# A change to a kernel

A Trainium2 kernel in raw Bass. Each change is traced through the code before it is run; then its result is given, and at the end why.

## The inputs

From the reference program:

~~~python
kernel_name = 'mk_seq_postln_d1_jaxref_r4_55e439'
~~~

The reference program's inputs, by name, type and shape:

~~~text
L0_attn_x: float32 [2, 2048, 256]
L0_attn_Wq: float32 [1024, 256]
L0_attn_Wk: float32 [1024, 256]
L0_attn_Wv: float32 [256, 256]
L0_attn_Wdl: float32 [192, 256]
L0_attn_Wdt: float32 [16, 256]
L0_attn_Wout: float32 [256, 256]
L0_attn_A_log: float32 [16]
L0_attn_dt_bias: float32 [16]
L0_attn_Lp: float32 [16, 12]
L0_attn_ln_g: float32 [256]
L0_attn_ln_b: float32 [256]
L0_ffn_wf: float32 [256, 256]
L0_ffn_uf: float32 [256, 256]
L0_ffn_bf: float32 [256]
L0_ffn_wi: float32 [256, 256]
L0_ffn_ui: float32 [256, 256]
L0_ffn_bi: float32 [256]
L0_ffn_wc: float32 [256, 256]
L0_ffn_uc: float32 [256, 256]
L0_ffn_bc: float32 [256]
L0_ffn_wo: float32 [256, 256]
L0_ffn_uo: float32 [256, 256]
L0_ffn_bo: float32 [256]
L0_ffn_in_c: float32 [256]
~~~

## The kernel

This version passes the check below. Parts that the changes do not touch are left out, as marked.

~~~python
import numpy as np
import concourse.bass as bass
from concourse import mybir
from contextlib import ExitStack
P = 128
F32 = mybir.dt.float32
F32R = mybir.dt.float32r
ALU = mybir.AluOpType
ACT = mybir.ActivationFunctionType
AX = mybir.AxisListType
H = 16
LV = 12
NL = LV + 1
NT = 4096
NC = NT // P
CB = 16
NSG = NC // 2
# ... lines 18 to 22 left out
C_TRI, C_ONE, C_ID = 0, 128, 256
C_M8, C_EPS, C_HALF, C_AT, C_CT = 384, 416, 417, 418, 930
C_END = 1442
# ... lines 26 to 28 left out
def bc(ap, axis, n):
    shape = list(ap.shape)
    shape.insert(axis, n)
    return ap.unsqueeze(axis).broadcast_to(shape)
STEPS = range(-3, NG + 13)
# ... lines 34 to 40 stand in the diff
    return out
def project_jobs(s):
    sg, j = (s + 9) // 8, (s + 9) % 8
    return [(sg, j)] if 1 <= sg < NSG else []
def chunk_at(s, d):
    return (s - d) // 4 if s >= d and (s - d) % 4 == 0 and (s - d) // 4 < NC else None
def split_x_at(s):
    return (s + 13) // 8 if s % 8 == 3 and 2 <= (s + 13) // 8 < NSG else None
def misc_jobs(s):
    out = []
    if 0 <= s < NG:
        ci, cc = s // 4, (s // 4) % CB
        if s % 4 == 0:
            out += [("keys", ci, 0), ("keys", ci, 1)]
        if s % 4 == 1 and cc:
            out += [("inter", ci, 0), ("inter", ci, 1)]
        if s % 4 == 2 and cc < CB - 1:
            out += [("state", ci, 0)]
# ... lines 59 to 75 stand in the diff
        def o(k):
            return ("o", 4 * blk - 4 + k) if 4 * blk - 4 + k >= 0 and blk + k // 4 > 0 else None
# ... lines 78 to 92 left out
    n = s - FIRST_FFN + 1
    return UNITS[n:] if s == STEPS[-1] else UNITS[n:n + 1]
# ... lines 95 to 100 stand in the diff
            return ctx.enter_context(nc.semaphore(name))
        banks = [ctx.enter_context(nc.psum_tensor(f"bank{i}", [P, 512], F32)) for i in range(8)]
        XP, YB, MB = banks[1:5], banks[5], banks[6:8]
# ... lines 104 to 110 stand in the diff
        fvs = sb("fvs", [P, 8])
        yt = sb("yt", [P, 256])
        oo = sb("oo", [P, 256])
        x1 = sb("x1", [P, 256])
# ... lines 115 to 128 left out
        def sb1(name, shape, dt=F32):
            return first.enter_context(nc.sbuf_tensor(name, shape, dt))
        xH, xL = [[sb1(f"{n}{i}", [P, 2, 256], F32R) for i in range(2)] for n in ("xH", "xL")]
        QT = [sb1(f"QT{i}", [P, 8, 256]) for i in range(2)]
        KT = [sb1(f"KT{i}", [P, 8, 256]) for i in range(2)]
        Kt = sb1("Kt", [P, 1024])
        V = [sb1(f"V{i}", [P, 2, 384]) for i in range(3)]
        Vw = [sb1(f"Vw{i}", [P, 2, 256]) for i in range(2)]
        pre = sb1("pre", [P, 2, 208])
        t1, t2, t3, t4 = [sb1(f"t{i}", [P, 2, 208]) for i in range(1, 5)]
        ll = sb1("ll", [P, 2, 208])
        eA = sb1("eA", [P, H])
        ng = sb1("ng", [P, 2, 4, 32])
        cgt = sb1("cgt", [P, 320])
# ... lines 143 to 158 stand in the diff
        c1 = [sb(f"c1{i}", [P, 2, 512]) for i in range(2)]
        c1H, c1L, c2H, c2L = [[sb(f"{n}{i}", [P, 2, 512], F32R) for i in range(2)] for n in ("c1H", "c1L", "c2H", "c2L")]
        cu = [sb(f"cu{i}", [P, 256]) for i in range(2)]
        hh = [sb(f"hh{i}", [P, 512]) for i in range(2)]
        st3 = sb("st3", [P, 4, 6])
        ident = cs[:, C_ID:C_ID + 128]
# ... lines 165 to 168 left out
        def kt(ap):
            return ap.rearrange("(k p) n -> p k n", p=P)
        xv = x.rearrange("(n p) d -> p n d", p=P)
        ov = out.rearrange("(t n p) d -> p t n d", t=2, p=P)
# ... lines 173 to 196 stand in the diff
        g_xl, g_sp, g_vw = sem("g_xl"), sem("g_sp"), sem("g_vw")
        g_own, g_wl, g_at, g_prod, g_ng = [sem(n) for n in ("g_own", "g_wl", "g_at", "g_prod", "g_ng")]
        g_rs1, g_x1, g_rs2 = sem("g_rs1"), sem("g_x1"), sem("g_rs2")
        g_wf, g_c0, g_c1l, g_c2l, g_hh, g_rs3 = [sem(n) for n in ("g_wf", "g_c0", "g_c1l", "g_c2l", "g_hh", "g_rs3")]
        m_free = [sem("m_free0"), sem("m_free1")]
        def wcol(n, mt=None):
            return slice(256 * n + 128 * mt, 256 * n + 128 * mt + 128) if mt is not None else slice(256 * n, 256 * n + 256)
        block = ctx.enter_context(nc.Block())
        @block.sync
        def _(e):
# ... lines 207 to 213 stand in the diff
            for i in (0, 2, 1, 3):
                for k in range(2):
                    c = slice(512 * i, 512 * i + 512)
                    e.dma_start(w0[k][:, c], kt(wqk)[:, k, c]).then_inc(l_wq[i], 16)
# ... lines 218 to 253 stand in the diff
                return e.matmul(o, a, b, start=start, stop=stop)
            def tr(o, i):
                return e.transpose(o, i, ident)
# ... lines 257 to 260 left out
            def exponents(ci):
                b = ci % 2
                e.wait_ge(d_ct, ci + 1)
                e.wait_ge(g_at, ci + 1)
                if ci:
                    e.wait_ge(d_w, 4 * ci)
# ... lines 267 to 273 left out
            def scores(ci, u):
                c, b = ci % 2, (ci // 2) % 2
                e.wait_ge(a_e, 4 * ci + 2 * u + 2)
# ... lines 277 to 281 left out
            def weigh(ci, u):
                sg, c = ci // 2, ci % 2
                e.wait_ge(d_w, 4 * ci + 2 * u + 2)
                if u == 0:
                    m, n = MISC["tok", sg, c]
                    e.wait_ge(m_free[m], n + 1)
                    if ci:
# ... lines 289 to 308 stand in the diff
                    e.wait_ge(a_qk, 8 * (ci // 2) + 8)
                for n in range(2):
                    m, u = MISC["keys", ci, n]
                    if u:
                        e.wait_ge(m_free[m], u)
                    for q in range(4):
                        t = tr(MB[m][:, 128 * q:128 * q + 128], KT[b][:, 4 * n + q, 128 * c:128 * c + 128])
# ... lines 316 to 336 stand in the diff
                e.wait_ge(m_free[m], u)
                km, ku = MISC["keys", ci, 0]
                e.wait_ge(m_free[km], ku + 1)
                km, ku = MISC["keys", ci, 1]
                e.wait_ge(m_free[km], ku + 1)
                e.wait_ge(g_vw, sg + 1)
                for q in range(8):
# ... lines 344 to 354 stand in the diff
                    t = mm(YB[:, 256:512], yt[:, 128 * k:128 * k + 128], wo[:, k, :], k == 0, k == 1)
                t.then_inc(p_op, 1)
            def decays(sg):
                m, u = MISC["cgt", sg, 0]
                e.wait_ge(d_gg, sg + 1)
                e.wait_ge(m_free[m], u)
# ... lines 361 to 367 left out
            def first_tokens():
                e.wait_ge(l_xt[0], 16)
# ... lines 370 to 375 left out
            def first_project(j):
                q = j % 2 == 0
                Q, m0 = banks[5 * (j % 2)], j if q else 8 + j - 1
# ... lines 379 to 389 left out
            def tokens(sg):
                b = sg % 2
                e.wait_ge(g_xl, sg)
                if sg == 1:
                    e.wait_ge(d_wl, 1)
                for c in range(2):
                    m, u = MISC["tok", sg, c]
                    if u:
                        e.wait_ge(m_free[m], u)
                    t = slice(128 * c, 128 * c + 128)
                    for k in range(2):
                        y = mm3(MB[m][:, 0:464], xH[b][:, k, t], xL[b][:, k, t], wtH[:, k, :], wtL[:, k, :], k == 0, k == 1)
                    y.then_inc(p_tok, 1)
            def project(sg, j):
                b, Q, q = sg % 2, banks[0], j % 2 == 0
                m0 = j if q else 8 + j - 1
# ... lines 406 to 485 left out
                first_project(j)
            e.wait_ge(l_cst, 16)
# ... lines 488 to 493 stand in the diff
                    exponents(ci)
                if (c1 := chunk_at(s, 4)) is not None:
                    weigh(c1, 0)
                if 0 <= ci < NC:
                    if n == 0:
                        keys(ci)
                    if n == 1:
                        scores(ci, 0)
                        if ci in INTER:
                            inter(ci)
                    if n == 2:
                        scores(ci, 1)
                        if ci in STATE:
# ... lines 507 to 519 stand in the diff
                    if j == 0:
                        tokens(sg)
# ... lines 522 to 531 left out
        def _(e):
            def act(o, i, f, **kw):
# ... lines 534 to 543 stand in the diff
                for k in range(2):
                    act(wH[:, k, c], w0[k][:, c], ACT.Copy).then_inc(a_wh, 1)
            def project(sg, j):
                n = 5 * (j % 2) if sg == 0 else 0
                b, q = sg % 2, j % 2 == 0
                m0 = j if q else 8 + j - 1
                src = banks[n][:, :].rearrange("p (m t) -> p m t", m=2)
                e.wait_ge(p_proj, 8 * sg + j + 1)
# ... lines 552 to 556 left out
                if q:
                    act(QT[b][:, m0:m0 + 2, :], src, ACT.Copy, scale=0.125).then_inc(a_qk, 1)
                else:
                    act(KT[b][:, m0 - 8:m0 - 6, :], src, ACT.Copy).then_inc(a_qk, 1)
            def tokens(sg, j):
                b = sg % 2
                if j == 0:
                    for c in range(2):
                        m, u = MISC["tok", sg, c]
                        e.wait_ge(d_pre, 2 * sg + c + 1)
                        if sg < 3 and c == 0:
                            e.wait_ge(g_v0, sg + 1)
                        if sg >= 3 and c == 0:
                            e.wait_ge(p_y, 4 * (sg - 3) + 4)
                        for u in range(2):
                            v = act(V[sg % 3][:, c, 192 * u:192 * u + 192].rearrange("p (n o d) -> p o n d", n=4, o=3)[:, 0:3:2],
                                    MB[m][:, 128 * u:128 * u + 128].rearrange("p (o n d) -> p o n d", o=2, n=4), ACT.Copy)
                        v.then_inc(m_free[m], 1)
                if j == 1:
                    e.wait_ge(d_abs, sg + 1)
                    act(t2[:, :, :], t1[:, :, :], ACT.Exp, scale=-1.0).then_inc(a_u, 1)
                    e.wait_ge(a_u, sg + 1)
                    act(t3[:, :, :], t2[:, :, :], ACT.Ln, bias=1.0).then_inc(a_l1, 1)
                    e.wait_ge(a_l1, sg + 1)
                    act(t4[:, :, :], t3[:, :, :], ACT.Exp, scale=-1.0).then_inc(a_lw, 1)
                if j == 8:
                    e.wait_ge(d_tm, sg + 1)
                    act(t2[:, :, :], t1[:, :, :], ACT.Ln).then_inc(a_ln, 1)
                if j == 4:
                    e.wait_ge(d_ll, sg + 1)
# ... lines 587 to 602 stand in the diff
                    e.wait_ge(d_w, 4 * ci)
                for q in range(4):
                    act(E[:, :, 32 * q:32 * q + 32], XP[q][:, :].rearrange("p (h t) -> p h t", h=H), ACT.Exp).then_inc(a_e, 1)
            def keys(ci):
                for n in range(2):
                    m, u = MISC["keys", ci, n]
                    e.wait_ge(p_kt, 2 * ci + n + 1)
# ... lines 610 to 627 stand in the diff
                    e.wait_ge(p_turn, 2 * TURN[blk, t] + k + 1)
                    if blk >= 2 and k == 0:
                        e.wait_ge(p_o, 2 * (4 * (blk - 2) + 4))
                    act(yH[t][i][:, k, :], banks[4 + k][:, :], ACT.Copy).then_inc(a_yh, 1)
# ... lines 632 to 664 left out
            act(eA[:, :], bv[:, B_AL:B_AL + H], ACT.Exp).then_inc(a_ea, 1)
            e.wait_ge(d_lp, 1)
            act(wtH[:, :, :], wt0, ACT.Copy).then_inc(a_wh, 1)
# ... lines 668 to 680 left out
            project(0, 5)
# ... lines 682 to 687 stand in the diff
                if (sg := split_x_at(s)) is not None:
                    split_x(sg)
                if 0 <= s - NG + 8 < 8:
# ... lines 691 to 698 stand in the diff
                    project(sg, j)
                for sg, j in token_jobs(s):
                    tokens(sg, j)
                for u in units_at(s):
# ... lines 703 to 706 left out
                    elif u[1] < 16:
                        outputs(u[1])
# ... lines 709 to 714 stand in the diff
                return e.scalar_tensor_tensor(out=o, in0=a, scalar=s, in1=b, op0=op0, op1=op1)
            def split_wq(i, n):
                c = slice(512 * i, 512 * i + 512)
                for k in range(2):
                    e.wait_ge(a_wh, 2 + 2 * n + k)
                    tt(wL[:, k, c], w0[k][:, c], wH[:, k, c], ALU.subtract).then_inc(d_wl, 1)
            def first_softplus():
                nonlocal made
                e.wait_ge(a_lw, 1)
                for a in (1.0, -1.0):
                    e.tensor_scalar(t1[:, :, :], (t2 if a > 0 else t1)[:, :, :], a, None, ALU.add).then_inc(d_own, 1)
                    made += 1
                    e.wait_ge(d_own, made)
                tt(t1[:, :, :], t1[:, :, :], t2[:, :, :], ALU.subtract).then_inc(d_own, 1)
                made += 1
                e.wait_ge(d_own, made)
                tt(t4[:, :, :], t4[:, :, :], t1[:, :, :], ALU.mult).then_inc(d_own, 1)
                made += 1
                e.wait_ge(d_own, made)
                tt(t3[:, :, :], t3[:, :, :], t4[:, :, :], ALU.subtract).then_inc(d_own, 1)
                made += 1
                e.wait_ge(d_own, made)
            def weights(ci, u):
                e.wait_ge(p_sc, 2 * ci + u + 1)
# ... lines 739 to 798 stand in the diff
                if ci % 2 == 0:
                    e.wait_ge(l_x[ci // 2], 16)
                tt(oo[:, :], YB[:, 256:512], xs[:, ci, :], ALU.add).then_inc(d_oo, 1)
                e.wait_ge(d_oo, ci + 1)
                e.bn_stats(st1[:, :], oo[:, :]).then_inc(d_own, 1)
                made += 1
                e.wait_ge(d_own, made)
                e.bn_aggr(mv1[:, :], st1[:, :]).then_inc(d_mv1, 1)
            def normalise(ci):
# ... lines 808 to 813 left out
                stt(oo[:, :], oo[:, :], mv1[:, 0:1], bv[:, B_G:B_G + 256], ALU.subtract, ALU.mult).then_inc(d_own, 1)
                made += 1
                e.wait_ge(d_own, made)
                stt(oo[:, :], oo[:, :], rs1[:, 0:1], bv[:, B_B:B_B + 256], ALU.mult, ALU.add).then_inc(d_nn, 1)
# ... lines 818 to 827 left out
            def tokens(sg, j):
# ... lines 829 to 838 left out
                if j == 8:
# ... lines 840 to 844 left out
                    e.wait_ge(d_own, made)
# ... lines 846 to 848 left out
                    tt(ng[:, :, :, 0:H], bc(sp4[:, :, :, LV], 2, 4), eA[:, :].unsqueeze(1).unsqueeze(1).broadcast_to([P, 2, 4, H]),
                       ALU.mult).then_inc(d_gg, 1)
                    e.tensor_scalar(t1[:, :, :], t3[:, :, :], TINY, None, ALU.max).then_inc(d_tm, 1)
                    e.tensor_scalar(t4[:, :, :], pre[:, :, :], LN2_64, 0.0, ALU.add, ALU.min).then_inc(d_own, 1)
                    made += 1
                if j == 3:
# ... lines 855 to 859 left out
                    e.tensor_copy(cgt[:, :], MB[m][:, 0:320]).then_inc(m_free[m], 1)
                if j == 4:
                    m, u = MISC["cgt", sg, 0]
                    cg = cgt[:, 0:32].rearrange("p (c h) -> p c h", c=2)
# ... lines 864 to 896 stand in the diff
                e.wait_ge(p_x, NC)
                e.wait_ge(p_b0, 1)
                d0, d1 = [t[:, :].rearrange("p (n t) -> p n t", t=128) for t in (hh[0], cu[0])]
                tt(d0, banks[0][:, :].rearrange("p (n t) -> p n t", t=128), bc(ident, 1, 4), ALU.mult).then_inc(d_own, 1)
                tt(d1, banks[1][:, 0:256].rearrange("p (n t) -> p n t", t=128), bc(ident, 1, 2), ALU.mult).then_inc(d_own, 1)
                made += 2
                bv0 = b0[:, :, :].rearrange("p m n -> p n m")
                e.wait_ge(d_own, made)
                e.tensor_reduce(bv0[:, 0:2, :], d0.rearrange("p (n m) t -> p n m t", m=2), AX.X, ALU.add).then_inc(d_own, 1)
                e.tensor_reduce(bv0[:, 2:3, :], d1.rearrange("p (n m) t -> p n m t", m=2), AX.X, ALU.add).then_inc(d_own, 1)
                made += 2
                e.wait_ge(d_own, made)
                b0f = b0[:, :, :].rearrange("p m n -> p (m n)")
                tt(b0f, b0f, fvs[:, 0:6], ALU.add).then_inc(d_b0, 1)
# ... lines 911 to 959 left out
            def out_norm(n):
                nonlocal made
                e.wait_ge(g_rs3, n + 1)
                e.tensor_scalar(xs[:, n, :], xs[:, n, :], mv3[:, n, 0:1], rs3[:, n:n + 1], ALU.subtract,
                                ALU.mult).then_inc(d_own, 1)
                made += 1
                n += 16
                e.tensor_scalar(xs[:, n, :], xs[:, n, :], mv3[:, n, 0:1], rs3[:, n:n + 1], ALU.subtract,
                                ALU.mult).then_inc(d_out, 1)
            e.wait_ge(l_wt, 16)
            e.wait_ge(l_bv, 16)
            tt(wt0[:, :, 256:464], wt0[:, :, 256:464], bc(bv[:, B_LP:B_LP + 208], 1, 2), ALU.mult).then_inc(d_lp, 1)
# ... lines 972 to 974 left out
            tt(wtL[:, :, :], wt0, wtH[:, :, :], ALU.subtract).then_inc(d_wl, 1)
# ... lines 976 to 978 left out
            tokens(0, 3)
            tokens(0, 4)
# ... lines 981 to 988 stand in the diff
                    first_bias()
# ... lines 990 to 1007 left out
                if (ci := chunk_at(s, 8)) is not None:
                    normalise(ci)
                if (ci := chunk_at(s, 9)) is not None:
# ... lines 1011 to 1019 stand in the diff
            def tt(o, a, b, op):
                return e.tensor_tensor(o, a, b, op)
            def split_x(sg):
                e.wait_ge(a_xh, sg)
# ... lines 1024 to 1030 stand in the diff
                e.tensor_scalar(t1[:, :, :], t2[:, :, :], 1.0, None, ALU.add).then_inc(g_own, 1)
                made += 1
                e.wait_ge(g_own, made)
                e.tensor_scalar(t1[:, :, :], t1[:, :, :], -1.0, None, ALU.add).then_inc(g_own, 1)
                made += 1
                e.wait_ge(g_own, made)
                tt(t1[:, :, :], t1[:, :, :], t2[:, :, :], ALU.subtract).then_inc(g_own, 1)
                made += 1
                e.wait_ge(g_own, made)
                tt(t4[:, :, :], t4[:, :, :], t1[:, :, :], ALU.mult).then_inc(g_own, 1)
                made += 1
                e.wait_ge(g_own, made)
                tt(t3[:, :, :], t3[:, :, :], t4[:, :, :], ALU.subtract).then_inc(g_sp, 1)
# ... lines 1044 to 1073 left out
            def root(rs, lr, var, done):
                nonlocal made
                n = list(var.shape)[1]
                tt(lr, var, cs[:, C_EPS:C_EPS + 1].broadcast_to([P, n]), ALU.add).then_inc(g_own, 1)
                made += 1
                e.wait_ge(g_own, made)
                tt(rs, lr, cs[:, C_HALF:C_HALF + 1].broadcast_to([P, n]), ALU.pow).then_inc(done, 1)
            def gates(blk, t, mt):
                y = blk % 2
                if t == 0:
# ... lines 1084 to 1086 left out
                    tt(c1L[y][:, mt, :], c1[y][:, mt, :], c1H[y][:, mt, :], ALU.subtract).then_inc(g_c1l, 1)
                elif blk < 3:
# ... lines 1089 to 1091 left out
                    tt(c2L[y][:, mt, :], gb[mt][1][:, :], c2H[y][:, mt, :], ALU.subtract).then_inc(g_c2l, 1)
            def outputs(n):
                e.wait_ge(a_hh, n + 1)
# ... lines 1095 to 1100 stand in the diff
                if n:
                    e.wait_ge(l_cst, 16)
                    levels(0, 0)
                c = slice(512 * i, 512 * i + 512)
                for k in range(2):
                    e.wait_ge(a_wh, 6 + 2 * n + k)
                    tt(wL[:, k, c], w0[k][:, c], wH[:, k, c], ALU.subtract).then_inc(g_wl, 1)
            split_x(1)
            decayed_values(0)
            for s in STEPS:
# ... lines 1111 to 1117 stand in the diff
                for u in units_at(s):
                    if u[0] == "g":
# ... lines 1120 to 1178 left out
def kernel(**a):
# ... lines 1180 to 1187 left out
    row = np.concatenate([lp, bi, f["A_log"], f["ln_g"], f["ln_b"], f["f_bo"]])
    fv = np.concatenate([np.stack([f["f_bf"], f["f_bi"], f["f_bc"]], 1).reshape(2, P, 3).transpose(1, 0, 2).reshape(P, 6),
                         f["f_in_c"].reshape(2, P).T], 1)
# ... lines 1191 to 1197 stand in the diff
        "cst": constants(),
        "bcv": np.broadcast_to(row, (P, B_END)),
# ... lines 1200 to 1203 left out
    aps = [nc.dram_tensor("in_" + k, v.shape, F32, kind="ExternalInput").ap() for k, v in data.items()]
    aps.append(nc.dram_tensor("out_0", (NT, 256), F32, kind="ExternalOutput").ap())
# ... lines 1206 to 1208 left out
~~~

## The check

Each version is built for the chip and then run in the instruction-level simulator with its race detector on. The run must end, and the outputs must be finite and agree with the reference within bounds. A version can fail by a data race, a semaphore race, a deadlock, NaN or inf, wrong values, a read of memory that it has not written, or a refusal by the build. The simulator fills memory that was never written with NaN and refuses most reads of bytes that still belong to an earlier tile.

## Change 1, to the kernel above

~~~diff
--- before.py
+++ after.py
@@ -34,7 +34,7 @@
 FIRST_FFN = NG + 3
 def token_jobs(s):
     out = []
-    for d, j in ((13, 7), (0, 0), (0, 1), (1, 2), (3, 8), (5, 3), (7, 4), (8, 5)):
+    for d, j in ((12, 7), (0, 0), (0, 1), (1, 2), (3, 8), (5, 3), (7, 4), (8, 5)):
         n = s + 11 - d
         if n % 8 == 0 and (0 if j == 7 else 1) <= n // 8 < NSG:
             out.append((n // 8, j))
@@ -59,17 +59,27 @@
     for sg, j in token_jobs(s):
         if j == 3:
             out += [("cgt", sg, 0)]
+        if j == 5:
+            out += [("cft", sg, 0)]
     for sg, j in token_jobs(s):
         if j == 0:
             out += [("tok", sg, 0), ("tok", sg, 1)]
     return out
 MISC = {}
 for _s in range(-4, NG):
-    for _job in misc_jobs(_s) if _s > -4 else [("tok", 0, 0), ("tok", 0, 1), ("cgt", 0, 0)]:
+    for _job in misc_jobs(_s) if _s > -4 else [("tok", 0, 0), ("tok", 0, 1), ("cgt", 0, 0), ("cft", 0, 0)]:
         MISC[_job] = (len(MISC) % 2, len(MISC) // 2)
 INTER = {ci: n for n, ci in enumerate([c for c in range(NC) if c % CB])}
 STATE = {ci: n for n, ci in enumerate([c for c in range(NC) if c % CB < CB - 1])}
-MERGE = {ci: n for n, ci in enumerate([c for c in STATE if c % 2])}
+MERGE = {ci: n for n, ci in enumerate([c for c in STATE if c % 4 == 3])}
+def runs(cc):
+    out = []
+    for l in [l for l in range(4) if cc >> l & 1]:
+        if out and out[-1][0] + out[-1][2] == l:
+            out[-1][2] += 1
+        else:
+            out.append([l, bin(cc & (1 << l) - 1).count("1"), 1])
+    return out
 def ffn_units():
     units = [("t", 0, 0), ("t", 0, 1), ("g", 0, 0, 0), ("g", 0, 0, 1)]
     for blk in range(4):
@@ -95,6 +105,7 @@
 def program(nc, x, xT, wqk, wtok, wout, wffn, cst, bcv, fv, out):
     ctx = ExitStack()
     with ctx:
+        scr = nc.dram_tensor("scr", (8, 8, 2, 128), F32, kind="Internal").ap()
         def sb(name, shape, dt=F32):
             return ctx.enter_context(nc.sbuf_tensor(name, shape, dt))
         def sem(name):
@@ -104,7 +115,7 @@
         xs = sb("xs", [P, NC, 256])
         wH, wL = [sb(n, [P, 2, 2048], F32R) for n in ("wH", "wL")]
         wtH, wtL = [sb(n, [P, 2, 464], F32R) for n in ("wtH", "wtL")]
-        xt = [sb(f"xt{i}", [P, 2, 256]) for i in range(3)]
+        xt = [sb(f"xt{i}", [P, 2, 256]) for i in range(2)]
         wo = sb("wo", [P, 2, 256])
         cs = sb("cs", [P, C_CT])
         bv = sb("bv", [P, B_END])
@@ -143,16 +154,18 @@
         dcol = sb1("dcol", [P, 2, H])
         dv = sb1("dv", [P, 2, H])
         dec = [sb1(f"dec{i}", [P, 2, 8]) for i in range(2)]
-        coef = [sb1(f"coef{i}", [P, 2, H, 4]) for i in range(2)]
+        cf = sb1("cf", [P, 2, 64])
+        cT = sb1("cT", [64, 256])
+        cB = [sb1(f"cB{i}", [P, 4, 2, 128]) for i in range(2)]
         prod = sb1("prod", [P, H, 8, 4])
-        C = sb1("C", [P, 2, H, 32])
+        C = sb1("C", [P, H, 32])
         CT = [sb1(f"CT{i}", [P, 512]) for i in range(2)]
         AT = [sb1(f"AT{i}", [P, 4, 128]) for i in range(2)]
         E = sb1("E", [P, H, 128])
         W = sb1("W", [P, H, 128])
-        S = sb1("S", [P, 8, 4, 16])
-        zt = sb1("zt", [P, 1024])
-        zr = [sb1(f"zr{i}", [P, 256]) for i in range(2)]
+        S = sb1("S", [P, 4, 4, 48])
+        zt = sb1("zt", [P, 4, 256])
+        zs = [sb1(f"zs{i}", [P, 256]) for i in range(2)]
         first.close()
         yH, yL = [[[sb(f"{n}{t}{i}", [P, 2, 512], F32R) for i in range(2)] for t in range(2)] for n in ("yH", "yL")]
         gb = [[sb(f"g{i}{n}", [P, 512]) for n in range(3)] for i in range(2)]
@@ -173,24 +186,25 @@
         l_wt, l_cst, l_wo, l_out, l_c = sem("l_wt"), sem("l_cst"), sem("l_wo"), sem("l_out"), sem("l_c")
         l_bv, l_b2 = sem("l_bv"), sem("l_b2")
         l_wq = [sem(f"l_wq{i}") for i in range(4)]
-        l_xt = [sem(f"l_xt{i}") for i in range(3)]
+        l_xt = [sem(f"l_xt{i}") for i in range(2)]
+        l_sc, l_cB = sem("l_sc"), [sem("l_cB0"), sem("l_cB1")]
         l_x = [sem(f"l_x{i}") for i in range(NSG)]
         p_tok, p_proj, p_cg = sem("p_tok"), sem("p_proj"), sem("p_cg")
         p_sc, p_x, p_y, p_kt = sem("p_sc"), sem("p_x"), sem("p_y"), sem("p_kt")
-        p_in, p_st, p_yt, p_op = sem("p_in"), sem("p_st"), sem("p_yt"), sem("p_op")
-        g_v0 = sem("g_v0")
+        p_in, p_st, p_op, p_cf = sem("p_in"), sem("p_st"), sem("p_op"), sem("p_cf")
+        g_v0, g_s0 = sem("g_v0"), sem("g_s0")
         p_b0, p_turn, p_gate, p_o = sem("p_b0"), sem("p_turn"), sem("p_gate"), sem("p_o")
         a_wh, a_xh, a_ea, a_qk = sem("a_wh"), sem("a_xh"), sem("a_ea"), sem("a_qk")
         a_u, a_l1, a_lw, a_ln = sem("a_u"), sem("a_l1"), sem("a_lw"), sem("a_ln")
         a_dv, a_dec, a_coef = sem("a_dv"), sem("a_dec"), sem("a_coef")
-        a_e, a_yt = sem("a_e"), sem("a_yt")
+        a_e = sem("a_e")
         a_wf, a_c0, a_yh, a_g = sem("a_wf"), sem("a_c0"), sem("a_yh"), sem("a_g")
         a_c1, a_c2, a_hh = sem("a_c1"), sem("a_c2"), sem("a_hh")
         d_own, d_wl, d_pre, d_abs = sem("d_own"), sem("d_wl"), sem("d_pre"), sem("d_abs")
         d_lp = sem("d_lp")
         d_gg, d_tm, d_ll = sem("d_gg"), sem("d_tm"), sem("d_ll")
         d_red, d_ct = sem("d_red"), sem("d_ct")
-        d_w, d_zr, d_S = sem("d_w"), sem("d_zr"), sem("d_S")
+        d_w, d_yt, d_S = sem("d_w"), sem("d_yt"), sem("d_S")
         d_oo, d_mv1, d_nn, d_mv2, d_x2 = [sem(n) for n in ("d_oo", "d_mv1", "d_nn", "d_mv2", "d_x2")]
         d_b0, d_y, d_c1, d_c2 = sem("d_b0"), [sem("d_y0"), sem("d_y1")], sem("d_c1"), sem("d_c2")
         d_c2l, d_mv3, d_out = sem("d_c2l"), sem("d_mv3"), sem("d_out")
@@ -207,7 +221,22 @@
             def load_x(sg):
                 e.dma_start(xs[:, 2 * sg:2 * sg + 2, :], xv[:, 2 * sg:2 * sg + 2, :]).then_inc(l_x[sg], 16)
             def load_xt(sg):
-                e.dma_start(xt[sg % 3][:, :, :], kt(xT)[:, :, 256 * sg:256 * sg + 256]).then_inc(l_xt[sg % 3], 16)
+                e.dma_start(xt[sg % 2][:, :, :], kt(xT)[:, :, 256 * sg:256 * sg + 256]).then_inc(l_xt[sg % 2], 16)
+            def load_coefs(sg):
+                m, u = MISC["cft", sg, 0]
+                e.wait_ge(m_free[m], u + 1)
+                e.dma_start(scr.rearrange("a l c t -> (a l) (c t)"), cT[:, :]).then_inc(l_sc, 16)
+                e.wait_ge(l_sc, 16 * sg + 16)
+                for c in range(2):
+                    ci = 2 * sg + c
+                    if ci in INTER:
+                        if ci >= 2 and ci - 2 in INTER:
+                            for h in range(2):
+                                m, u = MISC["inter", ci - 2, h]
+                                e.wait_ge(m_free[m], u + 1)
+                        for a in range(8):
+                            e.dma_start(cB[c][16 * a:16 * a + 16, :, :, :].rearrange("p l u t -> p (l u) t"),
+                                        scr[a, :, c, :].partition_broadcast(16)).then_inc(l_cB[c], 16)
             load_xt(0)
             e.dma_start(wt0, kt(wtok)).then_inc(l_wt, 16)
             e.dma_start(bv[:, 0:B_G], bcv[:, 0:B_G]).then_inc(l_bv, 16)
@@ -218,36 +247,35 @@
                 if i == 2:
                     e.dma_start(cs[:, :], cst[:, 0:C_CT]).then_inc(l_cst, 16)
                     load_xt(1)
-            for c in range(2):
-                e.dma_start(C[:, c, :, :].rearrange("p h l -> p (h l)"), cst[:, C_CT:C_END]).then_inc(l_c, 16)
+            e.dma_start(C[:, :, :].rearrange("p h l -> p (h l)"), cst[:, C_CT:C_END]).then_inc(l_c, 16)
             e.dma_start(wo[:, :, :], kt(wout)).then_inc(l_wo, 16)
             load_x(0)
-            load_xt(2)
             e.dma_start(bv[:, B_G:B_END], bcv[:, B_G:B_END]).then_inc(l_b2, 16)
             e.dma_start(fvs[:, :], fv).then_inc(l_b2, 16)
             load_x(1)
-            for sg in range(3, NSG):
-                if sg == 3:
-                    e.wait_ge(p_proj, 8)
-                else:
-                    e.wait_ge(g_xl, sg - 3)
-                load_xt(sg)
-                load_x(sg - 1)
-            load_x(NSG - 1)
+            e.wait_ge(p_proj, 8)
+            load_xt(2)
+            for sg in range(NSG):
+                load_coefs(sg)
+                if sg + 3 < NSG:
+                    e.wait_ge(g_xl, sg + 1)
+                    load_xt(sg + 3)
+                if sg + 2 < NSG:
+                    load_x(sg + 2)
             e.wait_ge(g_xl, NSG - 1)
             for n in range(8):
-                if n >= 3:
-                    e.wait_ge(g_wf, n - 2)
-                e.dma_start(xt[n % 3][:, :, :], wffn.rearrange("(k p) w n -> p k w n", p=P)[:, :, n, :]).then_inc(
-                    l_xt[n % 3], 16)
+                if n >= 2:
+                    e.wait_ge(g_wf, n - 1)
+                e.dma_start(xt[n % 2][:, :, :], wffn.rearrange("(k p) w n -> p k w n", p=P)[:, :, n, :]).then_inc(
+                    l_xt[n % 2], 16)
             for n in range(16):
                 e.wait_ge(d_out, n + 1)
                 e.dma_start(ov[:, :, n, :], xs[:, n:n + 17:16, :]).then_inc(l_out, 16)
             e.wait_ge(l_out, 16 * 16)
         def xt_landed(sg):
-            return 16 * (sg // 3 + 1)
+            return 16 * (sg // 2 + 1)
         def wf_landed(n):
-            return 16 * (len(range(n % 3, NSG, 3)) + n // 3 + 1)
+            return 16 * (NSG // 2 + n // 2 + 1)
         @block.tensor
         def _(e):
             def mm(o, a, b, start=True, stop=True):
@@ -289,20 +317,14 @@
                         e.wait_ge(d_oo, ci)
                     if ci == 0:
                         e.wait_ge(g_v0, 3)
-                for o in range(2):
+                for k in range(2):
                     for n in range(4):
-                        h = 8 * u + 4 * o + n
-                        v = 192 * u + 48 * n + 16 * o
-                        y = e.matmul(YB[32 * n:32 * n + 32, 128 * u:128 * u + 128], V[sg % 3][:, c, v:v + 32],
-                                     W[:, h, :], start=u == 0 and o == 0, stop=False,
+                        h = 8 * k + 4 * u + n
+                        v = 192 * k + 48 * n + 16 * u
+                        y = e.matmul(YB[32 * n:32 * n + 32, 128 * k:128 * k + 128], V[sg % 3][:, c, v:v + 32],
+                                     W[:, h, :], start=u == 0 and k == 0, stop=u == 1,
                                      tile_position=(0, 32 * n), skip_group_check=True)
                 y.then_inc(p_y, 1)
-            def add_inter(ci):
-                e.wait_ge(d_zr, INTER[ci] + 1)
-                for k in range(2):
-                    y = e.matmul(YB[:, 128 * k:128 * k + 128], zr[ci % 2][:, 128 * k:128 * k + 128], ident,
-                                 start=False, stop=True, skip_group_check=True)
-                y.then_inc(p_yt, 1)
             def keys(ci):
                 c, b = ci % 2, (ci // 2) % 2
                 if c == 0:
@@ -316,21 +338,33 @@
                     t.then_inc(p_kt, 1)
             def inter(ci):
                 cc, c, b = ci % CB, ci % 2, (ci // 2) % 2
-                n = 16 * cc.bit_length()
                 if ci - 1 in MERGE:
                     e.wait_ge(d_S, MERGE[ci - 1] + 1)
                 else:
                     m, u = MISC["state", ci - 1, 0]
                     e.wait_ge(m_free[m], u + 1)
-                (m0, u0), (m1, u1) = MISC["inter", ci, 0], MISC["inter", ci, 1]
-                e.wait_ge(m_free[m0], u0)
-                e.wait_ge(m_free[m1], u1)
-                for q in range(8):
-                    for h, m in enumerate((m0, m1)):
-                        r = slice(64 * h, 64 * h + 64)
-                        t = mm(MB[m][:, n * q:n * q + n], QT[b][r, q, 128 * c:128 * c + 128],
-                               S[r, q, 0:cc.bit_length(), :].rearrange("p b d -> p (b d)"))
+                for k in range(2):
+                    m, u = MISC["inter", ci, k]
+                    e.wait_ge(m_free[m], u)
+                for l, i, w in runs(cc):
+                    for i in range(i, i + w):
+                        for o in range(2):
+                            for n in range(4):
+                                for k in range(2):
+                                    r = slice(64 * k, 64 * k + 64)
+                                    t = e.matmul(MB[MISC["inter", ci, k][0]][32 * n:32 * n + 32, 128 * i:128 * i + 128],
+                                                 S[r, l, n, 16 * o:16 * o + 32], QT[b][r, 4 * o + n, 128 * c:128 * c + 128],
+                                                 start=i == 0 and o == 0, stop=o == 1,
+                                                 tile_position=(64 * k, 32 * n), skip_group_check=True)
+                        l += 1
                 t.then_inc(p_in, 1)
+            def turn_coefs(sg):
+                m, u = MISC["cft", sg, 0]
+                e.wait_ge(a_coef, sg + 1)
+                e.wait_ge(m_free[m], u)
+                for c in range(2):
+                    t = tr(MB[m][0:64, 128 * c:128 * c + 128], cf[:, c, :])
+                t.then_inc(p_cf, 1)
             def state(ci):
                 sg, c, b = ci // 2, ci % 2, (ci // 2) % 2
                 m, u = MISC["state", ci, 0]
@@ -344,11 +378,11 @@
                     for h in range(2):
                         k = 64 * h
                         t = e.matmul(MB[m][k:k + 64, 16 * q:16 * q + 16], Kt[:, 128 * q + k:128 * q + k + 64],
-                                     Vw[b][:, c, 32 * q + 16 * h:32 * q + 16 * h + 16], start=True, stop=True,
+                                     Vw[b][:, c, 128 * h + 16 * q:128 * h + 16 * q + 16], start=True, stop=True,
                                      tile_position=(0, k))
                 t.then_inc(p_st, 1)
             def out_proj(ci):
-                e.wait_ge(a_yt, ci + 1)
+                e.wait_ge(d_yt, ci + 1)
                 if ci == 0:
                     e.wait_ge(l_wo, 16)
                 for k in range(2):
@@ -488,6 +522,7 @@
             decays(0)
             for j in range(4, 8):
                 first_project(j)
+            turn_coefs(0)
             for s in STEPS:
                 ci, n = s // 4, s % 4
                 if 0 <= ci < NC and n == 0:
@@ -507,13 +542,13 @@
                             state(ci)
                 if (c1 := chunk_at(s, 5)) is not None:
                     weigh(c1, 1)
-                    if c1 in INTER:
-                        add_inter(c1)
                 if (c1 := chunk_at(s, 7)) is not None:
                     out_proj(c1)
                 for sg, j in token_jobs(s):
                     if j == 3:
                         decays(sg)
+                    if j == 5:
+                        turn_coefs(sg)
                 for sg, j in project_jobs(s):
                     project(sg, j)
                 for sg, j in token_jobs(s):
@@ -534,10 +569,10 @@
                 return e.activation(o, i, f, **kw)
             def split_x(sg):
                 i = sg % 2
-                e.wait_ge(l_xt[sg % 3], xt_landed(sg))
+                e.wait_ge(l_xt[sg % 2], xt_landed(sg))
                 if sg >= 3:
                     e.wait_ge(p_proj, 8 * (sg - 2) + 8)
-                act(xH[i][:, :, :], xt[sg % 3][:, :, :], ACT.Copy).then_inc(a_xh, 1)
+                act(xH[i][:, :, :], xt[sg % 2][:, :, :], ACT.Copy).then_inc(a_xh, 1)
             def split_wq(i):
                 e.wait_ge(l_wq[i], 32)
                 c = slice(512 * i, 512 * i + 512)
@@ -587,16 +622,27 @@
                     if sg >= 2:
                         m, u = MISC["state", max(c for c in STATE if c < 2 * sg - 2), 0]
                         e.wait_ge(m_free[m], u + 1)
-                        e.wait_ge(d_zr, INTER[2 * sg - 3] + 1)
                     if sg >= 1:
                         e.wait_ge(g_vw, sg)
                     act(dv[:, :, :], dcol[:, :, :], ACT.Exp).then_inc(a_dv, 1)
                     for e2 in range(2):
                         r = slice(64 * e2, 64 * e2 + 64)
-                        act(dec[b][r, :, :], cgt[r, 32:64].rearrange("p (c q e) -> p c q e", c=2, e=2)[:, :, :, e2],
+                        act(dec[b][r, :, :], cgt[r, 32:64].rearrange("p (c e q) -> p c e q", c=2, e=2)[:, :, e2, :],
                             ACT.Exp, scale=-1.0).then_inc(a_dec, 1)
-                    act(coef[b][:, :, :, :].rearrange("p c h b -> p (c h) b"),
-                        ll[:, :, :].rearrange("p c (h l) -> p (c h) l", l=NL)[:, :, 8:12], ACT.Exp).then_inc(a_coef, 1)
+                    if sg >= 1:
+                        e.wait_ge(p_cf, sg)
+                    for c in range(2):
+                        for k in range(2):
+                            a = act(cf[:, c, k:64:2].rearrange("p (n o l) -> p n o l", n=4, o=2),
+                                    ll[:, c, 104 * k:104 * k + 104].rearrange("p (o n l) -> p n o l", o=2, n=4)[:, :, :, 8:12],
+                                    ACT.Exp)
+                    a.then_inc(a_coef, 1)
+                if j == 5:
+                    m, u = MISC["cft", sg, 0]
+                    e.wait_ge(p_cf, sg + 1)
+                    if sg >= 1:
+                        e.wait_ge(l_sc, 16 * sg)
+                    act(cT[:, :], MB[m][0:64, 0:256], ACT.Copy).then_inc(m_free[m], 1)
             def exps(ci):
                 e.wait_ge(p_x, ci + 1)
                 if ci:
@@ -610,18 +656,11 @@
                     if ci - 1 in STATE and n == 0:
                         e.wait_ge(p_st, STATE[ci - 1] + 1)
                     act(Kt[:, 512 * n:512 * n + 512], MB[m][:, :], ACT.Copy).then_inc(m_free[m], 1)
-            def turn_y(ci):
-                e.wait_ge(p_y, 2 * ci + 2)
-                if ci in INTER:
-                    e.wait_ge(p_yt, INTER[ci] + 1)
-                if ci:
-                    e.wait_ge(p_op, ci)
-                act(yt[:, :], YB[:, 0:256], ACT.Copy).then_inc(a_yt, 1)
             def split_ffn(n):
-                e.wait_ge(l_xt[n % 3], wf_landed(n))
+                e.wait_ge(l_xt[n % 2], wf_landed(n))
                 if n == 0:
                     e.wait_ge(p_proj, 8 * NSG)
-                act(wH[:, :, wcol(n)], xt[n % 3][:, :, :], ACT.Copy).then_inc(a_wf, 1)
+                act(wH[:, :, wcol(n)], xt[n % 2][:, :, :], ACT.Copy).then_inc(a_wf, 1)
             def turn_block(blk, t):
                 i = blk % 2
                 for k in range(2):
@@ -682,6 +721,7 @@
             tokens(0, 4)
             project(0, 6)
             project(0, 7)
+            tokens(0, 5)
             for s in STEPS:
                 if 0 <= s < NG and s % 4 == 0:
                     exps(s // 4)
@@ -691,8 +731,6 @@
                     split_ffn(s - NG + 8)
                 if s == NG - 4:
                     act(c0H[:, :, :], bc(c0, 2, 128), ACT.Copy).then_inc(a_c0, 1)
-                if (ci := chunk_at(s, 6)) is not None:
-                    turn_y(ci)
                 if 0 <= s < NG and s % 4 == 0:
                     keys(s // 4)
                 for sg, j in project_jobs(s):
@@ -709,6 +747,7 @@
         @block.vector
         def _(e):
             made = 0
+            summed = {}
             def tt(o, a, b, op):
                 return e.tensor_tensor(o, a, b, op)
             def stt(o, a, s, b, op0, op1):
@@ -739,60 +778,86 @@
                 e.wait_ge(a_e, 4 * ci + 4)
                 if ci:
                     e.wait_ge(p_y, 2 * ci + u - 1)
-                for o in range(2):
-                    hs = slice(8 * u + o, 8 * u + 8, 2)
-                    tt(W[:, hs, :], XP[2 * u + o][:, :].rearrange("p (h t) -> p h t", h=4), E[:, hs, :],
+                for k in range(2):
+                    hs = slice(8 * k + 4 * u, 8 * k + 4 * u + 4)
+                    tt(W[:, hs, :], XP[2 * u + k][:, :].rearrange("p (h t) -> p h t", h=4), E[:, hs, :],
                        ALU.mult).then_inc(d_w, 1)
             def inter(ci):
-                cc, sg, c, b = ci % CB, ci // 2, ci % 2, (ci // 2) % 2
-                nb = cc.bit_length()
-                if c == 0:
-                    e.wait_ge(a_coef, sg + 1)
-                elif ci == 1:
-                    e.wait_ge(a_coef, 1)
-                if INTER[ci]:
-                    e.wait_ge(d_zr, INTER[ci])
-                z5 = zt[:, 0:256 * nb].rearrange("p (q e b d) -> p q e b d", q=8, e=2, d=16)
-                for h in range(2):
-                    m, u = MISC["inter", ci, h]
-                    e.wait_ge(p_in, INTER[ci] + 1)
-                    src = MB[m][:, 0:128 * nb].rearrange("p (q b d) -> p q b d", q=8, d=16)
-                    tt(z5[:, :, h, :, :], src, bc(coef[b][:, c, h:H:2, 0:nb], 3, 16), ALU.mult).then_inc(m_free[m], 1)
-                for h in range(2):
-                    m, u = MISC["inter", ci, h]
+                nonlocal made
+                cc, c = ci % CB, ci % 2
+                n = bin(cc).count("1")
+                e.wait_ge(p_in, INTER[ci] + 1)
+                e.wait_ge(l_cB[c], 128 * len([i for i in INTER if i <= ci and i % 2 == c]))
+                for k in range(2):
+                    m, u = MISC["inter", ci, k]
+                    for l, i, w in runs(cc):
+                        src = MB[m][:, 128 * i:128 * i + 128 * w].rearrange("p (l t) -> p l t", l=w)
+                        if n == 1:
+                            o = zs[ci % 2][:, 128 * k:128 * k + 128].unsqueeze(1)
+                        else:
+                            o = zt[:, i:i + w, 128 * k:128 * k + 128]
+                        z = tt(o, src, cB[c][:, l:l + w, k, :], ALU.mult)
+                    z.then_inc(m_free[m], 1)
+                for k in range(2):
+                    m, u = MISC["inter", ci, k]
                     e.wait_ge(m_free[m], u + 1)
-                if ci - 2 in INTER:
-                    e.wait_ge(p_yt, INTER[ci - 2] + 1)
-                e.tensor_reduce(zr[ci % 2][:, :].rearrange("p (k n o d) -> p k o n d", k=2, n=4, o=2),
-                                zt[:, 0:16 * nb * 16].rearrange("p (k o n b d) -> p k o n d b", k=2, o=2, n=4, d=16), AX.X,
-                                ALU.add).then_inc(d_zr, 1)
+                if n == 4:
+                    tt(zt[:, 0:2, :], zt[:, 0:2, :], zt[:, 2:4, :], ALU.add).then_inc(d_own, 1)
+                if n == 3:
+                    tt(zt[:, 0, :], zt[:, 0, :], zt[:, 2, :], ALU.add).then_inc(d_own, 1)
+                if n > 2:
+                    made += 1
+                    e.wait_ge(d_own, made)
+                if n > 1:
+                    tt(zs[ci % 2][:, :], zt[:, 0, :], zt[:, 1, :], ALU.add).then_inc(d_own, 1)
+                    made += 1
+                summed[ci] = made
+            def turn_y(ci):
+                e.wait_ge(p_y, 2 * ci + 2)
+                if ci:
+                    e.wait_ge(p_op, ci)
+                if ci in INTER:
+                    e.wait_ge(d_own, summed[ci])
+                    tt(yt[:, :], YB[:, 0:256], zs[ci % 2][:, :], ALU.add).then_inc(d_yt, 1)
+                else:
+                    e.tensor_copy(yt[:, :], YB[:, 0:256]).then_inc(d_yt, 1)
             def state(ci):
                 nonlocal made
                 cc, sg, c, b = ci % CB, ci // 2, ci % 2, (ci // 2) % 2
                 nb, z = cc.bit_length(), ((cc + 1) & -(cc + 1)).bit_length() - 1
+                def part(l):
+                    return S[:, l, :, :].rearrange("p n (o d) -> p o n d", o=3)[:, 0:3:2]
                 m, u = MISC["state", ci, 0]
                 e.wait_ge(a_dec, 2 * sg + 2)
+                if ci == 0:
+                    e.wait_ge(g_s0, 1)
                 if ci in INTER:
                     e.wait_ge(p_in, INTER[ci] + 1)
                 if nb:
-                    s3 = S[:, :, 0:nb, :].rearrange("p q b d -> p q (b d)")
-                    tt(s3, s3, bc(dec[b][:, c, :], 2, 16 * nb), ALU.mult).then_inc(d_own, 1)
-                    made += 1
+                    for o in range(2):
+                        s4 = S[:, 0:nb, :, 32 * o:32 * o + 16]
+                        tt(s4, s4, bc(dec[b][:, c, 4 * o:4 * o + 4], 1, nb).unsqueeze(3).broadcast_to([P, nb, 4, 16]),
+                           ALU.mult).then_inc(d_own, 1)
+                        made += 1
                     e.wait_ge(d_own, made)
                 e.wait_ge(p_st, STATE[ci] + 1)
-                src = MB[m][:, 0:128].rearrange("p (q n) -> p q n", q=8)
+                src = MB[m][:, 0:128].rearrange("p (o n d) -> p o n d", o=2, n=4)
                 if z == 0:
-                    e.tensor_copy(S[:, :, 0, :], src).then_inc(m_free[m], 1)
+                    e.tensor_copy(part(0), src).then_inc(m_free[m], 1)
                 else:
-                    tt(S[:, :, z, :], src, S[:, :, 0, :], ALU.add).then_inc(m_free[m], 1)
-                e.wait_ge(m_free[m], u + 1)
+                    tt(part(z), src, part(0), ALU.add).then_inc(m_free[m], 1)
                 for l in range(1, z):
-                    tt(S[:, :, z, :], S[:, :, z, :], S[:, :, l, :], ALU.add).then_inc(d_own, 1)
-                    made += 1
-                    e.wait_ge(d_own, made)
-                if z:
-                    e.memset(S[:, :, 0:z, :], 0.0).then_inc(d_S, 1)
+                    if l == 1:
+                        e.wait_ge(m_free[m], u + 1)
+                    last = l == z - 1
+                    tt(S[:, z, :, :], S[:, z, :, :], S[:, l, :, :], ALU.add).then_inc(d_S if last else d_own, 1)
+                    if not last:
+                        made += 1
+                        e.wait_ge(d_own, made)
+                if z > 1:
                     e.wait_ge(d_S, MERGE[ci] + 1)
+                else:
+                    e.wait_ge(m_free[m], u + 1)
             def out_proj(ci):
                 nonlocal made
                 e.wait_ge(p_op, ci + 1)
@@ -864,33 +929,31 @@
                     tot = cgt[:, 32:64].rearrange("p (c h) -> p c h", c=2)
                     e.wait_ge(m_free[m], u + 1)
                     e.wait_ge(a_ln, sg + 1)
-                    if sg == 0:
-                        e.wait_ge(l_c, 32)
                     if sg >= 1:
                         e.wait_ge(g_prod, 2 * sg)
                         e.wait_ge(a_coef, sg)
-                        e.wait_ge(d_ct, 2 * sg)
                     tt(dcol[:, :, :], cg, tot, ALU.subtract).then_inc(d_own, 1)
                     made += 1
                     tt(t2[:, :, :], t2[:, :, :], t4[:, :, :], ALU.add).then_inc(d_own, 1)
                     made += 1
                     e.wait_ge(d_own, made)
                     t2v = t2[:, :, :].rearrange("p c (h l) -> p (c h) l", l=NL)
-                    tt(C[:, :, :, 24:28].rearrange("p c h l -> p (c h) l"), t2v[:, :, 4:8], bc(cgt[:, 0:32], 2, 4),
-                       ALU.subtract).then_inc(d_own, 1)
-                    made += 1
                     tt(ll[:, :, :].rearrange("p c (h l) -> p (c h) l", l=NL), t2v, bc(cgt[:, 0:32], 2, NL),
                        ALU.subtract).then_inc(d_ll, 1)
             def turn_levels(ci):
                 nonlocal made
                 c = ci % 2
                 e.wait_ge(g_prod, ci + 1)
-                e.tensor_reduce(C[:, c, :, 16:24], prod[:, :, :, :], AX.X, ALU.max).then_inc(d_red, 1)
+                if ci == 0:
+                    e.wait_ge(l_c, 16)
+                e.tensor_copy(C[:, :, 24:28], ll[:, c, :].rearrange("p (h l) -> p h l", l=NL)[:, :, 4:8]).then_inc(d_own, 1)
+                made += 1
+                e.tensor_reduce(C[:, :, 16:24], prod[:, :, :, :], AX.X, ALU.max).then_inc(d_red, 1)
                 e.wait_ge(d_red, ci + 1)
                 if ci >= 2:
                     e.wait_ge(p_x, ci - 1)
                 e.wait_ge(d_own, made)
-                e.transpose(CT[c][:, :], C[:, c, :, :].rearrange("p h l -> p (h l)")).then_inc(d_ct, 1)
+                e.transpose(CT[c][:, :], C[:, :, :].rearrange("p h l -> p (h l)")).then_inc(d_ct, 1)
             def first_bias():
                 nonlocal made
                 e.wait_ge(p_y, 2 * NC)
@@ -981,8 +1044,13 @@
             turn_levels(0)
             split_wq(2, 1)
             for s in STEPS:
+                if (ci := chunk_at(s, 6)) is not None:
+                    turn_y(ci)
                 if 0 <= s < NG and s % 4 in (2, 3):
                     weights(s // 4, s % 4 - 2)
+                for sg, j in token_jobs(s - 1):
+                    if j in (5, 7):
+                        turn_levels(2 * sg + (j - 5) // 2)
                 if (ci := chunk_at(s, 7)) is not None:
                     out_proj(ci)
                 if s == FIRST_FFN:
@@ -1011,9 +1079,6 @@
                     outer_stats(ci)
                 if (ci := chunk_at(s, 11)) is not None:
                     outer_norm(ci)
-                for sg, j in token_jobs(s):
-                    if j in (5, 7):
-                        turn_levels(2 * sg + (j - 5) // 2)
         @block.gpsimd
         def _(e):
             made = 0
@@ -1024,7 +1089,7 @@
                 if sg >= 3:
                     e.wait_ge(p_proj, 8 * (sg - 2) + 8)
                 i = sg % 2
-                tt(xL[i][:, :, :], xt[sg % 3][:, :, :], xH[i][:, :, :], ALU.subtract).then_inc(g_xl, 1)
+                tt(xL[i][:, :, :], xt[sg % 2][:, :, :], xH[i][:, :, :], ALU.subtract).then_inc(g_xl, 1)
             def softplus(sg):
                 nonlocal made
                 e.wait_ge(a_lw, sg + 1)
@@ -1095,6 +1160,7 @@
                 dst = xs[:, n:n + 17:16, :]
                 tt(dst, dst, hh[n % 2][:, :].rearrange("p (t n) -> p t n", t=2), ALU.add).then_inc(g_hh, 1)
             e.memset(ng[:, :, :, :], 0.0).then_inc(g_ng, 1)
+            e.memset(S[:, :, :, :], 0.0).then_inc(g_s0, 1)
             for v in V:
                 e.memset(v[:, :, :], 0.0).then_inc(g_v0, 1)
             for n, i in enumerate((1, 3)):
@@ -1111,7 +1177,7 @@
                 if 0 <= s - NG + 8 < 8:
                     n = s - NG + 8
                     e.wait_ge(a_wf, n + 1)
-                    tt(wL[:, :, wcol(n)], xt[n % 3][:, :, :], wH[:, :, wcol(n)], ALU.subtract).then_inc(g_wf, 1)
+                    tt(wL[:, :, wcol(n)], xt[n % 2][:, :, :], wH[:, :, wcol(n)], ALU.subtract).then_inc(g_wf, 1)
                 if s == NG - 4:
                     e.wait_ge(a_c0, 1)
                     tt(c0L[:, :, :], bc(c0, 2, 128), c0H[:, :, :], ALU.subtract).then_inc(g_c0, 1)
@@ -1191,7 +1257,7 @@
     data = {
         "x": x,
         "xT": x.T,
-        "wqk": np.concatenate([f["Wq"], f["Wk"]], 0).T,
+        "wqk": np.concatenate([f[n].reshape(2, 8, 64, 256).transpose(1, 0, 2, 3).reshape(1024, 256) for n in ("Wq", "Wk")]).T,
         "wtok": np.concatenate([f["Wv"], dlt], 0).T,
         "wout": f["Wout"].T.reshape(2, 2, 4, 16, 256).transpose(0, 2, 1, 3, 4).reshape(256, 256),
         "wffn": np.stack([f["f_" + n].T for n in ("wf", "wi", "wc", "uf", "ui", "uc", "wo", "uo")], 1),
~~~

### Trace

1. Hunks in order.
- `token_jobs`: job 7 moves from distance 13 to 12.
- `misc_jobs`: new job `("cft", sg, 0)`, before the `tok` pair; in `MISC`'s initial list it comes last. `MERGE` narrows to c % 4 == 3. `runs` is new.
- New DRAM `scr`. `xt` goes from 3 slots to 2.
- SBUF: `cf`, `cT`, `cB` added, `coef` gone, `C` single, `S` [P,4,4,48], `zt`/`zs` reshaped.
- Semaphores: `l_sc`, `l_cB`, `p_cf`, `g_s0`, `d_yt` in; `p_yt`, `a_yt`, `d_zr` out.
- Sync: `load_coefs`, new load order.
- PE: `weigh` reordered, `add_inter` gone, `inter` rewritten, `turn_coefs` new, `state` column order, `out_proj` waits `d_yt`.
- ACT: `cf` exps, job j == 5 copying to `cT`, `turn_y` removed.
- DVE: `weights`, `inter`, `state` rewritten, `turn_y` added, `turn_levels` in the loop one step after its token job.
- GpSimd: memset of `S`. Host: head order of Wq and Wk.

2. Head order. `reshape(2, 8, 64, 256).transpose(1, 0, 2, 3)` puts head 8k+q in tile q, rows 64k. `state` reads `Vw` at 128h+16q, which is head 8h+q. `weigh` reads W head 8k+4u+n and V at 192k+48n+16u: for u = 0 that is (value, zeros), for u = 1 (zeros, value). `wout` keeps (k, n, o, d). These agree.

3. `inter` on PE. `S[r, l, n, 16*o:16*o + 32]` is (value, gap) or (gap, value); the gap is zero from the memset, which `state(0)` orders by `g_s0`. `start=i == 0 and o == 0` clears each quadrant of each bank once, so columns with i > 0 meet clear bits and overwrite. Row tiles k = 0 and 1 go to consecutive `MISC` entries, hence different banks. For cc = 5, `runs` gives [0,0,1] and [2,1,1]; DVE reads the same columns. No fault.

4. Does `state` need the dropped memset of low levels? After cc = 3, levels 0 and 1 are stale, but `runs(4)` reads only level 2, and cc = 4 has z = 0, so `part(0)` is overwritten. For cc = 7, l = 1 raises `d_own` and l = 2 raises `d_S`. `MERGE` covers exactly cc 3, 7, 11. Consistent.

5. Coefficient layout. `cf` column is 16n+8o+2l+k, so `scr` has a = 2n+o and inner index 2l+k. Rows 16a..16a+15 of `cB` are partitions 32n+16o+d. This matches the output of `inter`.

6. Can `scr` be overwritten while the broadcasts still read it? The write for sg+1 waits for its `cft` to be freed. On PE that job first waits for its bank, whose previous user is `inter(2sg+1, 0)`, and DVE passes that only after the `l_cB[1]` total. `inter(2sg)` comes earlier on DVE. Ordered.

7. `xt` with two slots. `load_xt(3)` goes to slot 1 after `g_xl` >= 1, the split of group 1; `load_xt(sg + 3)` waits for `g_xl` sg+1, the same slot. FFN: eight earlier loads per slot, `NSG // 2 + n // 2 + 1`. Counts hold.

8. `C` single. Copy ci overwrites `C` after `transpose(ci-1)`. In step 2, `weights(0,0)` runs before `turn_levels(1)` and waits for `a_e` 4, hence `p_x` 1, hence `d_ct` 1. In step 6, `weights(1,0)` covers `turn_levels(2)` likewise. Closed.

9. YB. `turn_y(ci)` waits for `p_y` 2ci+2, and `out_proj(ci)` waits for `d_yt`. The next `weigh(ci+1,0)` waits for `d_oo` ci+1. The bank is never shared in time. The tt has only one PSUM input, so it is legal.

10. SBUF grows by 8192+1024+512+1024 and shrinks by 2048+1024+2048, net +5632 bytes. The total needs undeclared lines left out, so it cannot be formed.

11. Now the slot order of `cft` against the engine orders. At s = 5: job 5 has d = 8, n = 5+11-8 = 8, so sg = 1. Job 0 has d = 0, n = 16, so sg = 2. Both distances are equal mod 8, so the two share a step whenever both groups are in the range of `token_jobs`. `misc_jobs(5)` yields inter(1,0), inter(1,1), cft(1), tok(2,0), tok(2,1). Call the positions L to L+4. `len(MISC) % 2` gives cft(1) at L+2 and tok(2,1) at L+4 the same bank m, and uses u and u+1.

12. PE at s = 5: `inter(1)`, then `turn_coefs(1)`, `project`, `tokens(2)`. In `tokens`, c = 1 does `e.wait_ge(m_free[m], u)` with tok's u, one above cft's. That needs cft(1) freed. Its only release is on ACT, in j == 5: `act(cT[:, :], MB[m][0:64, 0:256], ACT.Copy).then_inc(m_free[m], 1)`.

13. Does ACT reach j == 5 before it needs tok(2,1)? The tuple lists (0, 0) before (8, 5), so `token_jobs(5)` returns (2,0), (2,1), then (1,5). ACT runs `for sg, j in token_jobs(s): tokens(sg, j)` in that order. `tokens(2, 0)` loops c in 0, 1 and does `e.wait_ge(d_pre, 2 * sg + c + 1)`, that is 5 and then 6.

14. What raises `d_pre` to 6? The DVE line is left out, but ACT copies V out of the tok bank on the strength of that wait, so it must follow the PE product for tok(2,1), which the `p_tok` increment marks. That product is held at PE by `m_free[m]`.

15. The cycle: ACT `tokens(2,0)`, c = 1, waits for `d_pre` 6; this waits for PE `tokens(2)`, c = 1; PE waits for cft(1) to be freed; cft(1) is freed by ACT `tokens(1,5)`, queued behind the first wait. Could another increment meet PE's wait? Each bank use releases once, and later users of bank m come after it on PE, so the count stays one short. The Trainium skill ("TensorE: Matmul & The Clock Gate") says that ACT is strict FIFO, so j == 5 cannot overtake.

16. Does group 0 escape? Its `cft` follows the `tok` pair and `cgt` in the initial list, and ACT calls `tokens(0, 5)` alone before the loop. So the prologue runs, and the stop comes at s = 5.

17. Weighing: layouts, flags, DRAM reuse and slot counts hold. The SBUF sum stays open as a lesser risk. The ACT/PE cycle at step 5 is independent of timing and certain on every schedule. The forecast is a deadlock before chunk 2 is reached.

Verdict before the run: it deadlocks (chance of passing: 5 in 100).

### Result

The version deadlocked.

~~~text
DeadlockException: Deadlock detected!
simulate(): machine quiescent with 55 timeline(s) still parked — deadlock:
  core 0 I-11488: parked on SemWait { wait: SyncWait { sync_type: semaphore, id: 155, ant_name: Some("a_lw"), wait_mode: sem_ge_imm, wait_value: Some(3), wait_reg: None }, receive_overhead_ns: 35 }
  core 0 I-7670: parked on SemWait { wait: SyncWait { sync_type: semaphore, id: 170, ant_name: Some("d_pre"), wait_mode: sem_ge_imm, wait_value: Some(6), wait_reg: None }, receive_overhead_ns: 8 }
[cut]
~~~

## Trying a fix

Steps 12 to 15 found this fault. The message's `d_pre` wait value 6 is step 13's ACT wait in `tokens(2, 0)`; the parked `a_lw` 3 needs ACT's later `tokens(2, 1)`. The message is cut. ACT must serve (1, 5) before group 2's jobs.

~~~diff
--- before.py
+++ after.py
@@ -736,5 +736,5 @@
                 for sg, j in project_jobs(s):
                     project(sg, j)
-                for sg, j in token_jobs(s):
+                for sg, j in sorted(token_jobs(s)):
                     tokens(sg, j)
                 for u in units_at(s):
~~~

Only jobs 0, 1 and 5 share a step, so sorting by group puts (1, 5) before (2, 0) and (2, 1) on ACT, matching `turn_coefs` before `tokens` on PE. The copy then needs `inter(1)` released, which the `tok` banks needed before the change as well. Other engines keep their order. The risk is a second fault beyond step 5, such as a race over `scr`, `C` or the left-out DVE call order; none shows in the printed lines. Chance of passing: 77 in 100.

The patched version passed the check.

The run confirms that serving (1, 5) first on ACT removes the cycle, and no second fault showed; nothing ran on a chip. The patch cures the fault: `sorted(token_jobs(s))` changes the order only where job 5 shares a step with jobs 0 and 1. It adds no wait and gives up no part of the change. That the `d_pre` and `a_lw` waits are the ones named rests partly on left-out lines.

## Why change 1 failed

Releases of a shared bank must be reachable in `MISC` order on every queue. That rule comes from the code: PE takes a bank only at its predecessor's count. Before the change there was no `cft` job, so in that step ACT had no release of an earlier misc job to make behind its wait for the `tok` pair. The skill pages make ACT strict FIFO, so a chip would hang too; not run there.

The trace in hindsight. The forecast was right, and for the right cause; steps 11 to 15 decided it. Recounted: n = 8 and 16 at s = 5, positions L+2 and L+4, and 10752 − 5120 = 5632 bytes of growth. Step 14 rested on the left-out DVE line for `d_pre`; the parked wait for 6 supports it. The SBUF doubt of step 10 is settled: the version was built and simulated, and the patched version keeps those buffers. The layout, `scr`, `xt` and `C` checks of steps 2 to 9 are consistent with the patched version, which leaves those lines unchanged and passes.

To carry over. When a new job takes a slot in a rotating PSUM bank order, compare that order with each engine's issue order, within a step and across steps, including the engine that releases the bank. A release queued behind a wait for a later user of the same bank is a cycle.
